# A change to a kernel

A Trainium2 kernel in raw Bass. Each change is traced through the code before it is run; then its result is given, and at the end why.

## The inputs

From the reference program:

~~~python
kernel_name = 'mk_xattn_ffn_d2_seqx_r4_5add20'
~~~

The reference program's inputs, by name, type and shape:

~~~text
x: float32 [4, 512, 256]
ctx_1024: float32 [4, 512, 256]
L0_xattn_W_diff: float32 [256, 256]
L0_xattn_b_diff: float32 [256]
L0_xattn_ln_g: float32 [256]
L0_xattn_ln_b: float32 [256]
L0_xattn_W1: float32 [1024, 256]
L0_xattn_b1: float32 [1024]
L0_xattn_W2: float32 [256, 1024]
L0_xattn_b2: float32 [256]
L0_ffn_W_in: float32 [256, 256]
L0_ffn_b_in: float32 [256]
L0_ffn_W_gate: float32 [256, 8]
L0_ffn_b_gate: float32 [8]
L0_ffn_W1: float32 [8, 256, 1024]
L0_ffn_b1: float32 [8, 1024]
L0_ffn_W2: float32 [8, 1024, 256]
L0_ffn_b2: float32 [8, 256]
L0_ffn_W_out: float32 [256, 256]
L0_ffn_b_out: float32 [256]
L1_xattn_Wq: float32 [256, 256]
L1_xattn_bq: float32 [256]
L1_xattn_Wk: float32 [256, 256]
L1_xattn_bk: float32 [256]
L1_xattn_Wv: float32 [256, 256]
L1_xattn_bv: float32 [256]
L1_xattn_Wo: float32 [256, 256]
L1_xattn_bo: float32 [256]
L1_ffn_w_red: float32 [256, 16]
L1_ffn_wg: float32 [8, 16]
L1_ffn_W1: float32 [8, 256, 512]
L1_ffn_b1: float32 [8, 512]
L1_ffn_W2: float32 [8, 512, 256]
L1_ffn_b2: float32 [8, 256]
~~~

## The kernel

This version passes the check below. Parts that the changes do not touch are left out, as marked.

~~~python
import numpy as np
import concourse.bass as bass
from concourse import mybir
from contextlib import ExitStack
from itertools import islice
F32 = mybir.dt.float32
F32R = mybir.dt.float32r
F16 = mybir.dt.float16
I32 = mybir.dt.int32
U32 = mybir.dt.uint32
ALU = mybir.AluOpType
ACT = mybir.ActivationFunctionType
AX = mybir.AxisListType
NB, TB, P, D = 4, 4, 128, 256
NT = NB * TB
S = 512
# ... lines 17 to 22 left out
NH, HD = 16, 16
# ... lines 24 to 31 left out
    def wait_ge(self, sem, value):
        if value > self.seen.get(sem.name, 0):
            self.eng.wait_ge(sem, value)
            self.seen[sem.name] = value
class Steps:
    def __init__(self, sem):
        self.sem, self.n, self.last = sem, {}, None
# ... lines 39 to 42 left out
class Bank:
    def __init__(self, ap, full, out, use):
        self.ap, self.full, self.out = ap, full, out
        self.mm, self.ev, self.before = (full, use), (out, use), (out, use - 1)
class Ring:
# ... lines 48 to 56 left out
    def rest(self, w):
        assert self.at == self.total, (self.at, self.total)
        for i, (_, _, out) in enumerate(self.banks):
# ... lines 60 to 66 left out
def beside(main, *sides, drain=True):
    due = [0.0] * len(sides)
    for _ in main:
        for i, (side, rate) in enumerate(sides):
# ... lines 71 to 95 left out
def build(nc, a, out):
    ctx = ExitStack()
    with ctx:
        sems = {}
        def sem(name):
            if name not in sems:
                sems[name] = ctx.enter_context(nc.semaphore("s_" + name))
            return sems[name]
# ... lines 104 to 141 left out
        DT = [MZ(f"DT{i}", 128, 2, S) for i in range(2)]
        LT = [MZ(f"LT{i}", 128, 2, S) for i in range(2)]
        ET = [MZ(f"ET{i}", 128, 4, S) for i in range(2)]
# ... lines 145 to 150 left out
        HT = [MZ(f"HT{i}", 128, 2, 2, S, dt=F16) for i in range(2)]
        gt_at = MZ.at
        G32 = [MZ(f"G32_{i}", 128, S) for i in range(2)]
        GT = [MZ(f"GT{i}", 128, 2, S, dt=F16) for i in range(8)]
        FZ = Zone(nc, MZ.at, MZ.end - MZ.at)
        gz = Zone(nc, gt_at, 40 * K)
        KVC = [gz(f"KVC{i}", 128, 2, S) for i in range(2)]
        KHL = [gz(f"KHL{i}", 128, 2, S, dt=F32R) for i in range(2)]
        VAB = gz("VAB", 128, 4, NH, 32)
# ... lines 160 to 163 left out
        SR = [FZ(f"SR{i}", 128, CH) for i in range(2)] + [nc.alloc_sbuf_tensor_at(f"SRs{i}", [128, CH], F32, offset=o) for i, o in enumerate(stage)]
# ... lines 165 to 170 left out
        class Experts:
            def __init__(self, L, starts, hc, n, func, b1, b2, te, rings):
# ... lines 173 to 183 left out
                self.buf = nc.dram_tensor(f"buf{L}", (n * TOK, 2 * D), F16, kind="Internal").ap()
                self.obuf = nc.dram_tensor(f"obuf{L}", (n * TOK, D), F32, kind="Internal").ap()
# ... lines 186 to 206 left out
                self.pf = zone(f"pf{L}", 128, ns, NT)
        R0 = Routing(0, 2, N0, rz0, tei0, pi0)
        GB = [nc.alloc_sbuf_tensor_at(f"GB{i}", [128, 2, D], F32, offset=MZ.start + (32 + 2 * i if i < 8 else 96 + 2 * i) * K) for i in range(NT)]
        cz = Split2(Zone(nc, WA.start, 18 * K), Zone(nc, SZ.start, 16 * K))
        MO = [cz(f"MO{i}", 128, 4, D) for i in range(2)]
        MT = [cz(f"MT{i}", 128, 2, S) for i in range(2)]
        AT = Zone(nc, MZ.start, 128 * K)
        QS = [AT(f"QS{i}", 128, 8, S, dt=F32R) for i in range(3)]
        KS = [AT(f"KS{i}", 128, 8, S, dt=F32R) for i in range(2)]
        VA = [AT(f"VA{i}", 128, 4, NH, 32) for i in range(2)]
        EZ = Split2(Zone(nc, WA.start, 18 * K), Zone(nc, SZ.start, 16 * K))
        EX = [EZ(f"EX{i}", 128, 2, S) for i in range(8)]
        LZ = Zone(nc, bin_off, K)
        ln3 = [stats(LZ, "a0", 4), stats(LZ, "a1", 12)]
        shift = [LZ("shift0", 128, 4), LZ("shift1", 128, 12)]
        MT_off, QHL_off, CX_off = WA.start + 18 * K, AT.at, AT.at + 4 * K
        QHL = [AT("QHL0", 128, 2, S, dt=F32R)]
        CX = AT("CX", 128, 4, D)
        QHL.append(nc.alloc_sbuf_tensor_at("QHL1", [128, 2, S], F32R, offset=AT.at))
        XQ = AT("XQ", 128, 4, D)
        XTR = AT("XTR", 128, 2, S)
        last_zone = AT.at
        MTR = nc.alloc_sbuf_tensor_at("MTR", [128, S], F32R, offset=MT_off)
        AZ = Zone(nc, SZ.start + 16 * K, 3 * K)
        MXB = [AZ(f"MX{i}", 128, 4, NH) for i in range(2)]
# ... lines 232 to 237 stand in the diff
        lgz1, top1, idxu1 = BZ("lgz1", 128, NT, E), BZ("top1", 128, NT, 8), BZ("idxu1", 128, NT, 8)
        scr, pi1 = BZ("scr", 128, NT), BZ("pi1", 128, 1, NT)
        tei1 = [BZ(f"tei1_{i}", 1, N1) for i in range(3)]
        exz = BZ("exz", 128, NT, E)
        lng1 = [stats(BZ, f"g{i}", 4) for i in range(2)]
        rz1 = Zone(nc, CX_off, 4 * K)
        R1 = Routing(1, 1, N1, rz1, tei1, pi1)
        HL1 = nc.alloc_sbuf_tensor_at("HL1", [128, NT, 2 * D], F16, offset=MZ.start + 16 * K)
        VA_off = MZ.start + 80 * K
        SR1 = [nc.alloc_sbuf_tensor_at(f"SR1_{i}", [128, CH], F32, offset=VA_off + 4 * K * i) for i in range(2)]
        SR2 = [nc.alloc_sbuf_tensor_at(f"SR2_{i}", [128, CH], F32, offset=VA_off + 4 * K * i) for i in range(4)]
        XT1 = nc.alloc_sbuf_tensor_at("XT1", [128, 2, S], F32, offset=QHL_off)
        XR1 = nc.alloc_sbuf_tensor_at("XR1", [16, S], F32, offset=MT_off)
        EZ1 = Split2(Zone(nc, WA.start, 18 * K), Zone(nc, SZ.start, 16 * K))
        b2m1 = EZ1("b2m1", 128, E * D)
        E1 = Experts(1, [MZ.start + 32 * K, MZ.start + 48 * K, MZ.start + 64 * K, last_zone], 4, N1, ACT.Gelu, b1m1, b2m1, tei1, EZ1)
        GB1 = [nc.alloc_sbuf_tensor_at(f"GB1_{i}", [128, D], F32, offset=MZ.start + i * K) for i in range(NT)]
        PB = [ctx.enter_context(nc.psum_tensor(f"pb{i}", [128, 1024], F32)) for i in range(4)]
        bank_ap = {i: PB[i // 2][:, i % 2 * 512:i % 2 * 512 + 512] for i in range(8)}
        bank_ap |= {"p0": PB[0][:, :], "p2": PB[1][:, :]}
        xv = a["x"].rearrange("b (t p) d -> b p t d", p=128)
        cv = a["ctx_1024"].rearrange("b (t p) d -> b p t d", p=128)
        ov = out.rearrange("b (t p) d -> p (b t) d", p=128)
        ring_of, uses = {}, {}
        for name, ids, total in (
                ("T", [0, 1], 14 * NB), ("S", [2, 3, 4], 14 * NB), ("Y", [5, 6, 7], 21 * NB + 2),
                ("eX0", [0, 1], N0), ("eU0", [2, 3, 4], 4 * N0), ("eD0", [5, 6, 7], SUB * N0), ("cT", [4, 5], 2 * NB), ("cY", [6, 7], 4 * NB),
                ("M", ["p0", "p2"], (32 + 2 + 4 + 3 + 4) * NB + 7 * (NB - 1) + 1), ("S2", [4, 5, 6], 64 * NB), ("o", [7], 4 * NB), ("R", [4, 5, 6, 7], 7 + 2),
                ("eX1", [0, 1], N1), ("eU1", [2, 3, 4], 2 * N1), ("eD1", [5, 6, 7], SUB * N1)):
            ring_of[name] = ids, [uses.get(BANK[i], 0) for i in ids], total
            for k, i in enumerate(ids):
                uses[BANK[i]] = uses.get(BANK[i], 0) + (total + len(ids) - 1 - k) // len(ids)
        def ring(name):
            return Ring(bank_ap, sem, *ring_of[name])
        def cut(hi, lo, src):
            return [(src[:, c:c + CH], hi[:, c:c + CH], lo[:, c:c + CH]) for c in range(0, hi.shape[1], CH)]
        splits = dict(a=(cut(*W1x, a["W1T"].rearrange("p c n -> p (c n)")) + cut(*W2x, a["W2T"].rearrange("p c n -> p (c n)")), SR0),
                      m=(cut(E0.w1h, E0.w1l, a["w1m0"]), SR), p=(cut(E0.w2h, E0.w2l, a["w2m0"]), SRW),
                      n=(cut(E1.w1h, E1.w1l, a["w1m1"]), SR1), o=(cut(E1.w2h, E1.w2l, a["w2m1"]), SR2))
        chunk_dma, chunk_at, slot_of, loaded_chunks, split_chunks = {}, {}, {}, {}, 0
        for tag in "ampno":
            chunks, bufs = splits[tag]
            chunk_at[tag] = split_chunks
            for i in range(len(chunks)):
                slot = slot_of[tag, i] = ("p" if tag == "p" else "w") + str(i % len(bufs))
                loaded_chunks[slot] = loaded_chunks.get(slot, 0) + 16
                chunk_dma[tag, i] = (sem("d_" + slot), loaded_chunks[slot])
            split_chunks += len(chunks)
        def hi_token(tag, i):
            return sem("w_hi"), chunk_at[tag] + i + 1
        def lo_token(tag, i=-1):
            return sem("w_lo"), chunk_at[tag] + (i if i >= 0 else len(splits[tag][0]) - 1) + 1
# ... lines 290 to 296 stand in the diff
        def nop(*_):
            return iter(())
        def skip_split(tag):
            yield from pause(1 + 2 * len(splits[tag][0]))
        def order(p):
            p["start"]()
            kvs = chain(*[p["kv"](b) for b in range(NB)])
            h0 = chain(p["pre"](0), p["s_exp"](0))
            p["kv_load"](0)
            next(h0)
            p["kv_load"](1)
            p["loads1"]()
            sp0 = p["split"]("a")
            next(sp0)
            p["loads2"]()
            beside(h0, (kvs, 1.0), drain=False)
            for b in range(NB):
                weave(chain(p["pre"](b + 1), p["s_exp"](b + 1)) if b + 1 < NB else None, p["rest"](b),
                      p["mlp"](b - 1) if b else kvs, None if b else sp0, p["moe_pre"](b - 2) if b >= 2 else None)
                if b == 0:
                    p["kv_done"]()
                if b == 2:
                    p["zero_rows"]()
            p["stage1_done"]()
            sp1 = p["split"]("m")
# ... lines 322 to 368 left out
        def sync_program(sync):
            w = Waits(sync)
            n = {}
            bO, M, S2, s2 = ring("o"), ring("M"), ring("S2"), []
            def load(name, o, i):
                n[name] = n.get(name, 0) + 16
                return sync.dma_start(o, i).then_inc(sem("d_" + name), 16)
            def start():
# ... lines 377 to 380 left out
                for i, name in enumerate(["L0_xattn_ln_g", "L0_xattn_ln_b", "L0_xattn_b_diff", "L0_xattn_b2", "L0_ffn_b_out",
# ... lines 382 to 441 left out
            def experts(M, deep):
# ... lines 443 to 445 left out
                ob_ = M.obuf.rearrange("(j s p) d -> j p s d", p=128, s=SUB)
                w.wait_ge(sem(f"d_sc{L}"), 16 * (2 - L) * NT)
                def fetch(j):
                    if j < M.n:
                        if j >= 2:
                            w.wait_ge(*eX.take().ev)
                        load(f"ex{j % 2}", M.xr[j % 2][:, :, :], bv_[j])
                def store(j):
                    for s in range(SUB):
                        w.wait_ge(*eD.take().ev)
                    load(f"eo{j % 2}", ob_[j], M.ob[j % 2][:, :, :])
                fetch(0)
                fetch(1)
                for j in range(M.n):
                    fetch(j + 2)
                    if deep and j:
                        store(j - 1)
                    if not deep:
                        store(j)
                if deep:
                    store(M.n - 1)
            def qprep(b):
                yield from pause(5)
                for c in range(2):
                    M.take()
# ... lines 471 to 485 stand in the diff
                for c in range(2):
                    w.wait_ge(sem(f"d_kw{c}"), 16 * (b + 1))
                if b >= 2:
                    for k in s2[64 * (b - 2) + 32 * half + 29:64 * (b - 2) + 32 * half + 32]:
                        w.wait_ge(*k.ev)
                sv = kd[b].rearrange("q (j r b) c n -> j q r (b c) n", j=2, r=16)
                for j in range(2):
                    for g, x in enumerate((0, 1, 0)):
                        r0 = 64 * j + 16 * g
                        load(f"ks{b % 2}{half}", KS[b % 2][r0:r0 + 16, sl, :].bitcast(F32), sv[j, x][:, sl])
            def load_v(b):
                w.wait_ge(sem("d_vw"), 16 * (b + 1))
                if b >= 2:
                    w.wait_ge(bO.banks[0][2], bO.base[0] + 4 * (b - 1))
                load(f"va{b % 2}", VA[b % 2][:, :, :, :], vd[b])
                yield
            def clear(i):
                w.wait_ge(sem("rows"), 1)
                for j in range(2):
                    load(f"one{i}", KS[i][64 * j + 48:64 * j + 49, :, :].bitcast(F32),
                         MTR[64:65, :].bitcast(F32).unsqueeze(1).to_broadcast([1, 8, S]))
                load_half(i, 0)
                load_half(i, 1)
                weave(load_v(i))
            def maxima(b, ahead=None):
                for half in range(2):
                    for t in range(4):
                        if ahead is not None and (half, t) == (1, 3):
                            load_half(ahead, 0)
                        for _ in range(4):
                            M.skip(1)
# ... lines 517 to 525 stand in the diff
                load("we", b1m1[:, :], a["b1m1"])
                load("we", wred[:, :, :], a["wred"])
                load("we", wg8[:, :], a["L1_ffn_wg"])
            def attend(b, tails):
                def tail():
                    yield from pause(4)
                    M.skip(1)
                    yield from pause(GAP + 1)
                    for c in range(2):
                        M.take()
                        yield from pause(GAP)
                    for t in range(4):
                        M.take()
                        yield from pause(2)
                for n in range(32):
                    s2.extend([S2.take(), S2.take()])
                    yield
                    if n in (12, 20, 28):
                        M.skip(1)
                    yield
                tails[b] = tail() if b < NB - 1 else pause(24)
            def gate(b):
                yield from pause(GAP)
                for n in (GAP, GAP, GAP + 1):
                    M.skip(1)
                    yield from pause(n)
# ... lines 552 to 568 left out
        def tensor_program(pe):
            w = Waits(pe)
            T, Sx, Y, psum_m = ring("T"), ring("S"), ring("Y"), ring("M")
            o, cT, cY, S2, R = ring("o"), ring("cT"), ring("cY"), ring("S2"), ring("R")
            et, lt = {}, {}
            def transpose4(r, tiles):
                k = r.take()
                w.wait_ge(*k.before)
                for i, t in enumerate(tiles):
# ... lines 578 to 591 left out
            def s_exp(b):
                w.wait_ge(*lt[b].ev)
# ... lines 594 to 601 left out
            def rest(b):
                w.wait_ge(*et[b].ev)
# ... lines 604 to 606 left out
                for t in range(4):
# ... lines 608 to 613 left out
                    if t % 2 == 1:
                        yield
                        for tt in (t - 1, t):
                            kt = T.take()
                            w.wait_ge(*kt.before)
                            w.wait_ge(*us[tt].ev)
# ... lines 620 to 624 left out
                            w.wait_ge(*kt.ev)
# ... lines 626 to 634 left out
            def mlp(b):
# ... lines 636 to 638 left out
                for hc in range(8):
# ... lines 640 to 642 left out
                    for n, (wt, i, c) in enumerate(seq):
# ... lines 644 to 648 left out
                for t in range(4):
                    k = Y.take()
                    w.wait_ge(*k.before)
                    for hc in range(8):
                        w.wait_ge(sem("g_lo"), 8 * b + hc + 1)
                        for n, (i, x) in enumerate(((0, 0), (0, 1), (1, 0))):
# ... lines 655 to 659 left out
            def project(r, src, wi, c):
                k = r.take()
                w.wait_ge(*k.before)
                for kk in range(2):
                    ins = pe.matmul(k.ap[:, 0:S], Wqkv[:, wi, kk, c * 128:(c + 1) * 128], src[:, kk, :], start=kk == 0, stop=kk == 1)
# ... lines 665 to 678 left out
            def moe_pre(b):
# ... lines 680 to 686 left out
                w.wait_ge(*kx.ev)
# ... lines 688 to 695 left out
                w.wait_ge(*kh.ev)
# ... lines 697 to 699 left out
                w.wait_ge(*kx.ev)
# ... lines 701 to 720 left out
            def experts(M, deep):
# ... lines 722 to 726 left out
                def load(j):
                    k = eX.take()
                    w.wait_ge(*k.before)
                    w.wait_ge(sem("idh"), 1)
                    w.wait_ge(*tile_dma("x", L, j))
                    kh = k.ap.bitcast(F16).rearrange("p (c n) -> p c n", c=4)
                    for s in range(SUB):
                        for c in range(4):
                            ins = pe.transpose(kh[:, c, s * 128:(s + 1) * 128], M.xr[j % 2][:, s, c * 128:(c + 1) * 128], identh[:, :])
                    ins.then_inc(k.full, 1)
                    return k
                def up(j, kx):
# ... lines 739 to 742 left out
                    w.wait_ge(*kx.ev)
                    for g in range(hc_n // 2):
                        k = eU.take()
                        w.wait_ge(*k.before)
                        for h2 in range(2):
                            hc = 2 * g + h2
                            seq = [(M.w1h, c, c) for c in range(2)] + [(M.w1h, c, 2 + c) for c in range(2)] + [(M.w1l, c, c) for c in range(2)]
                            for i, (wt, c, xc) in enumerate(seq):
# ... lines 751 to 784 left out
            def combine(b):
# ... lines 786 to 790 left out
                w.wait_ge(*k.ev)
# ... lines 792 to 799 left out
            def qprep(b):
# ... lines 801 to 806 left out
                w.wait_ge(*k.ev)
# ... lines 808 to 810 left out
            def maxima(b, ahead=None):
                for half in range(2):
                    w.wait_ge(*q_loaded(b))
                    w.wait_ge(sem(f"d_ks{b % 2}{half}"), 96 * (b // 2 + 1))
                    for t in range(4):
                        for s in range(4 * half, 4 * half + 4):
                            k = psum_m.take()
                            w.wait_ge(*k.before)
                            for j in range(2):
                                ins = pe.matmul(k.ap[:, j * S:(j + 1) * S], QS[b % 3][64 * j:64 * j + 48, s, t * 128:(t + 1) * 128],
# ... lines 821 to 824 left out
                    w.wait_ge(*k.ev)
                    transpose4(psum_m, [MXB[b % 2][:, t, 8 * half:8 * half + 8] for t in range(4)])
                    yield
            def attend(b, tails):
                box = {}
                def av(q):
                    g, kc = divmod(q, 4)
                    if kc == 0:
                        box["o"] = o.take()
                        w.wait_ge(*box["o"].before)
                        w.wait_ge(sem(f"d_va{b % 2}"), 16 * (b // 2 + 1))
                    m = 32 * b + 2 * q
                    for k in exps[2 * m:2 * m + 4]:
                        w.wait_ge(*k.ev)
                    for i in range(4):
                        ins = pe.matmul(box["o"].ap[32 * i:32 * i + 32, :], VA[b % 2][:, kc, 4 * g + i, :], EX[(m + i // 2) % len(EX)][:, i % 2, :],
                                        start=kc == 0, stop=kc == 3)
                    ins.then_inc(box["o"].full if kc == 3 else sem("av"), 1)
                    if kc == 3:
                        box[g] = box["o"]
                def norm(g, r):
                    w.wait_ge(*box[g].ev)
                    k = r.take()
                    w.wait_ge(*k.before)
                    for t in range(4):
                        ins = pe.transpose(k.ap[:, t * 128:(t + 1) * 128], OS[g % 2][:, t * 128:(t + 1) * 128], ident[:, :])
                    ins.then_inc(k.full, 1)
                    return k
# ... lines 853 to 859 stand in the diff
                        pe.matmul(k.ap, KS[b % 2][64 * j:64 * j + 49, s, kc * 128:(kc + 1) * 128], QS[b % 3][64 * j:64 * j + 49, s, :],
                                  start=True, stop=True).then_inc(k.full, 1)
                        exps.append(k)
                    yield
                    if n in (12, 20, 28):
                        norm((n - 12) // 8, psum_m)
                    if n % 2 and n >= 3:
                        av((n - 3) // 2)
                    yield
                if b == NB - 1:
                    S2.rest(w)
                def tail():
                    r = R if b == NB - 1 else psum_m
                    av(15)
                    yield
                    yield from pause(3)
                    k = norm(3, r)
                    yield from pause(GAP + 1)
                    w.wait_ge(*k.ev)
                    cx = CX[:, :, :].rearrange("p a n -> p (a n)").rearrange("p (t d) -> p t d", t=4)
                    ks = []
                    for c in range(2):
                        ks.append(transpose4(r, [cx[:, t, c * 128:(c + 1) * 128] for t in range(4)]))
                        yield from pause(GAP)
                    for t in range(4):
                        k = r.take()
                        w.wait_ge(*k.before)
                        for c in range(2):
                            w.wait_ge(*ks[c].ev)
# ... lines 889 to 898 left out
            def gate(b):
# ... lines 900 to 904 left out
                w.wait_ge(*kx.ev)
                k = psum_m.take()
                w.wait_ge(*k.before)
                for c in range(2):
                    ins = pe.matmul(k.ap[0:16, 0:S], wred[:, c, :], XT1[:, c, :], start=c == 0, stop=c == 1)
# ... lines 910 to 912 left out
                w.wait_ge(*k.ev)
# ... lines 914 to 925 left out
        def scalar_program(act):
            w = Waits(act)
            T, Sx, Y, psum_m = ring("T"), ring("S"), ring("Y"), ring("M")
            o, cT, S2, R = ring("o"), ring("cT"), ring("S2"), ring("R")
            def bank(x):
                return x[:, 0:S]
# ... lines 932 to 1002 left out
            def split(tag):
# ... lines 1004 to 1013 left out
                for i, (_, hi, _) in enumerate(chunks):
# ... lines 1015 to 1018 left out
            def moe_pre(b):
# ... lines 1020 to 1028 left out
                w.wait_ge(*kh.ev)
# ... lines 1030 to 1048 left out
                    reg = act.value_load(M.te[1][0:1, j:j + 1].bitcast(I32), min_val=0, max_val=(E - 1) * hc_n)
                    for g in range(hc_n // 2):
                        x = j * (hc_n // 2) + g
                        k = eU.take()
                        w.wait_ge(*k.mm)
                        w.wait_ge(sem(f"mid{L}"), max(x - 1, 0))
                        for h2 in range(2):
                            ins = act.activation(M.m32[x % 2][:, h2, :], k.ap[:, h2 * TOK:(h2 + 1) * TOK], M.func,
                                                 bias=M.b1[:, bass.ds(reg + 2 * g + h2, 1)], scale=1.0 / WS)
                        ins.then_inc(k.out, 1)
                    eD.skip(SUB)
                if L == 0:
                    eD.rest(w)
            def combine(b):
                yield
                for t in range(4):
                    tt = 4 * b + t
                    w.wait_ge(sem(f"d_g{b}"), 8 * 16)
                    w.wait_ge(sem("ww"), 1)
                    act.activation(MO[b % 2][:, t, :], GB[tt][:, 0, :], ACT.Copy, scale=ww[:, 0, tt:tt + 1]).then_inc(sem("mo_a"), 1)
                    if t % 2:
                        yield
                for c in range(2):
                    read_out(cT, MT[b % 2][:, c, :])
                yield
# ... lines 1074 to 1081 stand in the diff
                    ins = act.activation(XQ[:, t, :], X[:, 4 * b + t, :], ACT.Identity, scale=nt[:, at + t:at + t + 1], bias=sh[:, at + t:at + t + 1])
                ins.then_inc(sem("xq"), 1)
                yield from pause(5)
                for c in range(2):
                    read_out(psum_m, XTR[:, c, :], view=bank)
                    yield from pause(GAP)
# ... lines 1088 to 1093 stand in the diff
                for half in range(2):
                    for _ in range(16):
                        psum_m.skip(1)
                        yield
                        yield
                    psum_m.skip(1)
                    yield
            def attend(b, tails):
                for n in range(32):
                    m = 32 * b + n
                    if m >= len(EX):
                        w.wait_ge(*av_token(m - len(EX)))
                    for i in range(2):
                        k = S2.take()
                        w.wait_ge(*k.mm)
                        act.activation(EX[m % len(EX)][:, i, :], k.ap, ACT.Exp, scale=0.25).then_inc(k.out, 1)
                    yield
                    if n in (10, 18, 26):
                        read_out(o, OS[(n - 10) // 8 % 2][:, :])
                    if n in (12, 20, 28):
                        psum_m.skip(1)
                    yield
                def tail():
                    r = R if b == NB - 1 else psum_m
                    yield
                    read_out(o, OS[1][:, :])
                    yield from pause(3)
                    r.skip(1)
                    yield from pause(GAP + 1)
                    for c in range(2):
                        if c and b == NB - 1:
                            r.skip(1)
                        else:
                            read_out(r, XTR[:, c, :], view=bank)
                        yield from pause(GAP)
                    for t in range(4):
                        r.skip(1)
                        yield from pause(2)
# ... lines 1132 to 1139 stand in the diff
                k = psum_m.take()
                w.wait_ge(sem("xg"), b + 1)
                act.activation(HL1[:, 4 * b:4 * b + 4, 0:D], XQ[:, :, :], ACT.Copy).then_inc(sem("x_hi1"), 1)
                yield
                w.wait_ge(*k.mm)
                act.activation(XR1[:, :], k.ap[0:16, 0:S], ACT.Copy).then_inc(k.out, 1)
                yield from pause(GAP)
                psum_m.skip(1)
                yield
                yield from pause(GAP)
            order(dict(start=nop, kv_load=nop, loads1=nop, loads2=nop, pre=pre, s_exp=s_exp, rest=rest, mlp=mlp, kv=kv, split=split,
                       moe_pre=moe_pre, kv_done=nop, zero_rows=nop, stage1_done=nop, mlp_done=nop, route=route, route_done=nop, experts=experts,
                       combine_begin=nop, combine=combine, clear=nop, norms=nop, qprep=qprep, load_half=nop,
                       load_v=lambda b: pause(1), maxima=maxima, attend_loads=nop, attend=attend, wg_norm=lambda: psum_m.skip(1), gate=gate,
                       attend_done=nop, finish=nop))
        def vector_program(v):
            w, c = Waits(v), Steps(sem)
            T, Sx, Y, psum_m = ring("T"), ring("S"), ring("Y"), ring("M")
            cY, R = ring("cY"), ring("R")
            def rsqrt(x, n, tmp, parts=128):
                y, i1, t1, hv = (tmp[0:parts, k * n:(k + 1) * n] for k in range(4))
                w.wait_ge(*c.last)
                v.tensor_single_scalar(i1.bitcast(I32), x.bitcast(I32), 1, ALU.logical_shift_right).then_inc(*c.up("v"))
                v.tensor_scalar(hv, x, -0.5, None, ALU.mult, ALU.bypass)
                w.wait_ge(*c.last)
# ... lines 1165 to 1172 left out
            def ln_stats(tiles, of, ready=None):
                st, mv, ve, tmp = of
                for i, t in enumerate(tiles):
# ... lines 1176 to 1233 left out
            def rest(b):
                i, q, z = b % 2, Q[b % 3], UZ
                w.wait_ge(sem("qb"), b + 1)
                for t in range(4):
# ... lines 1238 to 1243 left out
                    if t % 2 == 1:
                        yield
                        for tt in (t - 1, t):
# ... lines 1247 to 1250 left out
                            f_done[tt] = ky.ev
# ... lines 1252 to 1258 left out
                for cc in range(2):
                    k = T.take()
                    w.wait_ge(*k.mm)
                    v.tensor_scalar(z[:, :, cc * 128:(cc + 1) * 128], k.ap.rearrange("p (t n) -> p t n", t=4), pp[:, cc:cc + 1], pp[:, 2 + cc:3 + cc],
                                    ALU.mult, ALU.add).then_inc(k.out, 1)
                w.wait_ge(*k.ev)
                zc = z[:, :, :].rearrange("p t (c n) -> p c t n", c=2)
                hi = HT[b % 2][:, 0, :, :].rearrange("p c (t n) -> p c t n", t=4)
                for cc in range(2):
                    ins = v.tensor_copy(hi[:, cc], zc[:, cc])
                ins.then_inc(*c.up("h_hi"))
                yield
            def mlp(b):
                q = Q[b % 3]
                if b == 0:
                    for cc in range(2):
                        w.wait_ge(sem(f"d_kw{cc}"), 16 * NB)
                    w.wait_ge(sem("d_vw"), 16 * NB)
                for hc in range(8):
                    k = Sx.take()
                    w.wait_ge(*k.ev)
# ... lines 1280 to 1283 left out
                for t in range(4):
# ... lines 1285 to 1287 left out
                    o.append(k.ev)
# ... lines 1289 to 1299 left out
            def kv(b):
                for cc in range(2):
                    k = Sx.take()
                    w.wait_ge(sem("k_hi"), 2 * b + cc + 1)
                    w.wait_ge(sem(f"d_kw{cc}"), 16 * b)
                    v.scalar_tensor_tensor(out=KHL[cc][:, 1, :], in0=k.ap, scalar=pp[:, 14 + cc:15 + cc], in1=KHL[cc][:, 0, :].bitcast(F32),
# ... lines 1306 to 1314 left out
            def split(tag):
# ... lines 1316 to 1319 left out
                for i, (_, hi, lo) in enumerate(chunks):
# ... lines 1321 to 1324 left out
            def moe_pre(b):
# ... lines 1326 to 1346 left out
                w.wait_ge(*k.ev)
# ... lines 1348 to 1357 left out
            def route(r):
# ... lines 1359 to 1393 left out
                w.wait_ge(*k2.ev)
                cur = r.tot
                for i, sh in enumerate((1, 2, 4, 8)):
# ... lines 1397 to 1407 left out
                for i, sh in enumerate((1, 2, 4)):
# ... lines 1409 to 1420 left out
                for i, f in enumerate((2 * hc * 128, hc, D)):
# ... lines 1422 to 1427 left out
                w.wait_ge(*k1.ev)
# ... lines 1429 to 1438 left out
            def experts(M, deep):
# ... lines 1440 to 1444 left out
                def load(j):
                    k = eX.take()
                    w.wait_ge(*k.mm)
                    v.tensor_copy(M.xt[j % 2][:, :, :], k.ap.bitcast(F16).rearrange("p (c n) -> p c n", c=4)).then_inc(k.out, 1)
                def up(j):
                    for g in range(hc_n // 2):
# ... lines 1451 to 1453 left out
                        w.wait_ge(*k.ev)
# ... lines 1455 to 1477 left out
            def combine_begin():
                for j in (N0 - 2, N0 - 1):
                    w.wait_ge(*tile_dma("o", 0, j))
                v.memset(MTR[64:65, :].bitcast(F32), 1.0).then_inc(*c.up("rows"))
            def combine(b):
# ... lines 1483 to 1487 left out
                                           op0=ALU.mult, op1=ALU.add).then_inc(*c.up("mo"))
                    if t % 2:
                        yield
                yield
                w.wait_ge(sem("xo"), b + 1)
                for t in range(4):
                    k = cY.take()
                    w.wait_ge(*k.mm)
                    v.tensor_tensor(X[:, 4 * b + t, :], k.ap[:, 0:D], X[:, 4 * b + t, :], ALU.add).then_inc(k.out, 1)
                    x2_done[4 * b + t] = k.ev
                    if t % 2:
                        yield
            x2_done, x3_done = {}, {}
            def norms(bs):
                ts = [4 * b + t for b in bs for t in range(4)]
                of, sh = ln3[bs[0] > 0], shift[bs[0] > 0]
                sc = ln_stats([X[:, t, :] for t in ts], of, [x2_done[t] for t in ts])
                for i, (m, r) in enumerate(sc):
                    ins = v.scalar_tensor_tensor(out=sh[:, i:i + 1], in0=m, scalar=-1.0, in1=r, op0=ALU.mult, op1=ALU.mult)
                ins.then_inc(*c.up("ln3"))
            def qprep(b):
                yield from pause(5)
                for cc in range(2):
                    psum_m.take()
                    yield from pause(GAP)
# ... lines 1513 to 1520 stand in the diff
            def maxima(b, ahead=None):
                mx = MXB[b % 2]
                for half in range(2):
                    for t in range(4):
                        for s in range(4 * half, 4 * half + 4):
                            k = psum_m.take()
                            w.wait_ge(*k.mm)
                            v.tensor_reduce(mx[:, t, 2 * s:2 * s + 2], k.ap.rearrange("p (j n) -> p j n", j=2), AX.X, ALU.max).then_inc(k.out, 1)
                            yield
# ... lines 1530 to 1536 stand in the diff
                cxv = CX[:, :, :].rearrange("p a n -> p (a n)").rearrange("p (t h d) -> p t h d", t=4, h=NH)
                def norm(g, r):
                    k, rc = r.take(), RC[g % 2]
                    w.wait_ge(*k.mm)
                    kv_ = k.ap[:, 0:S].rearrange("p (t j x) -> p t j x", t=4, j=4)
                    v.reciprocal(rc[:, :, :, 0], kv_[:, :, :, 16]).then_inc(*c.up("v"))
                    w.wait_ge(*c.last)
                    v.tensor_tensor(cxv[:, :, 4 * g:4 * g + 4, :], kv_[:, :, :, 0:16], rc[:, :, :, :].to_broadcast([128, 4, 4, 16]),
                                    ALU.mult).then_inc(k.out, 1)
                for n in range(32):
                    yield
                    if n in (12, 20, 28):
                        norm((n - 12) // 8, psum_m)
                    yield
                def tail():
                    r = R if b == NB - 1 else psum_m
                    yield
                    yield from pause(3)
                    norm(3, r)
                    yield from pause(GAP + 1)
                    for cc in range(2):
                        k = r.take()
                        if cc and b == NB - 1:
                            w.wait_ge(*k.mm)
                            v.tensor_copy(XTR[:, cc, :], k.ap).then_inc(k.out, 1)
                        yield from pause(GAP)
                    w.wait_ge(sem("xbo"), b + 1)
                    for t in range(4):
                        k = r.take()
                        w.wait_ge(*k.mm)
                        v.tensor_tensor(X[:, 4 * b + t, :], k.ap[:, 0:D], X[:, 4 * b + t, :], ALU.add).then_inc(k.out, 1)
                        x3_done[4 * b + t] = k.ev
                        yield from pause(2)
                tails[b] = tail()
            def wg_norm():
                w.wait_ge(sem("d_we"), 3 * 16)
                v.tensor_tensor(wgt[:, 0:16], wg8[:, :], wg8[:, :], ALU.mult).then_inc(*c.up("v"))
                w.wait_ge(*c.last)
                v.tensor_reduce(wgt[:, 16:17], wgt[:, 0:16], AX.X, ALU.add).then_inc(*c.up("v"))
                rsqrt(wgt[:, 16:17], 1, wgt[:, 20:24], parts=E)
                w.wait_ge(*c.last)
                v.tensor_tensor(wgt[:, 17:18], wgt[:, 16:17], wgt[:, 20:21], ALU.mult).then_inc(*c.up("v"))
                w.wait_ge(*c.last)
                v.tensor_scalar(wgt[:, 17:18], wgt[:, 17:18], 1e-4, None, ALU.max, ALU.bypass).then_inc(*c.up("v"))
                w.wait_ge(*c.last)
                v.reciprocal(wgt[:, 18:19], wgt[:, 17:18]).then_inc(*c.up("v"))
                w.wait_ge(*c.last)
                v.tensor_scalar(wgt[:, 32:48], wg8[:, :], wgt[:, 18:19], None, ALU.mult, ALU.bypass).then_inc(*c.up("wgn"))
                k = psum_m.take()
                w.wait_ge(*k.mm)
# ... lines 1587 to 1593 stand in the diff
                ins.then_inc(*c.up("xg"))
                yield from pause(GAP)
                for cc in range(2):
                    psum_m.take()
                    yield from pause(GAP)
                psum_m.take()
                yield
                yield from pause(GAP)
                k = psum_m.take()
                yield
                w.wait_ge(*k.mm)
                v.tensor_copy(lgz1[:, 4 * b:4 * b + 4, :], k.ap[:, 0:4 * E].rearrange("p (t e) -> p t e", e=E)).then_inc(k.out, 1)
                w.wait_ge(*k.ev)
                for t in range(4 * b, 4 * b + 4):
                    ins = v.max(top1[:, t, :], lgz1[:, t, :])
                ins.then_inc(*c.up("v"))
                w.wait_ge(*c.last)
                for t in range(4 * b, 4 * b + 4):
                    ins = v.max_index(idxu1[:, t, :].bitcast(U32), top1[:, t, :], lgz1[:, t, :])
                ins.then_inc(*c.up("top1"))
                yield from pause(GAP)
            def finish():
                for t in range(NT):
                    w.wait_ge(sem(f"d_g{t // 4}"), (8 + 4) * 16)
                    ins = v.scalar_tensor_tensor(out=X[:, t, :], in0=GB1[t][:, :], scalar=scr[:, t:t + 1], in1=X[:, t, :], op0=ALU.mult, op1=ALU.add)
# ... lines 1619 to 1625 left out
        def pool_program(pool):
            w = Waits(pool)
            Sx, Y = ring("S"), ring("Y")
# ... lines 1629 to 1671 left out
            def kv(b):
                for c in range(2):
                    k = Sx.take()
                    w.wait_ge(*k.ev)
# ... lines 1676 to 1681 left out
                w.wait_ge(*k.ev)
# ... lines 1683 to 1698 left out
                w.wait_ge(sem(f"x_lo{L}"), NB)
                rows, buf = (HL, E0.buf) if L == 0 else (HL1, E1.buf)
                for t in range(NT):
                    for s in range(r.ns):
                        pool.indirect_dma_start(out=buf, out_offset=bass.IndirectOffsetOnAxis(ap=r.pi[:, s, t:t + 1].bitcast(U32), axis=0),
                                                in_=rows[:, t, :], in_offset=None).then_inc(sem(f"d_sc{L}"), 16)
                if L == 0:
                    for b in range(NB):
                        x = X[:, 4 * b:4 * b + 4, :]
                        pool.tensor_tensor(x, x, bout.unsqueeze(1).to_broadcast([128, 4, D]), ALU.add).then_inc(sem("xo"), 1)
            def gather(obuf, pi, s, t, dst):
                pool.indirect_dma_start(out=dst, out_offset=None, in_=obuf,
                                        in_offset=bass.IndirectOffsetOnAxis(ap=pi[:, s, t:t + 1].bitcast(U32), axis=0)).then_inc(sem(f"d_g{t // 4}"), 16)
            def combine(b):
                for j in (N0 - 2, N0 - 1):
                    w.wait_ge(*tile_dma("o", 0, j))
                for t in range(4 * b, 4 * b + 4):
                    for s in range(2):
                        gather(E0.obuf, pi0, s, t, GB[t][:, s, :])
                yield
                yield from pause(5)
            def qprep(b):
                yield from pause(5 + 2 * GAP)
                x = X[:, 4 * b:4 * b + 4, :]
                w.wait_ge(sem("xq"), b + 1)
# ... lines 1724 to 1729 stand in the diff
            def gate(b):
                yield from pause(3 * GAP)
                w.wait_ge(sem("x_hi1"), b + 1)
                hs = HL1[:, 4 * b:4 * b + 4, :]
                pool.tensor_tensor(hs[:, :, D:2 * D], XQ[:, :, :], hs[:, :, 0:D], ALU.subtract).then_inc(sem("x_lo1"), 1)
                yield from pause(2 * GAP + 2)
            def finish():
                for j in (N1 - 2, N1 - 1):
                    w.wait_ge(*tile_dma("o", 1, j))
                for t in range(NT):
                    gather(E1.obuf, pi1, 0, t, GB1[t][:, :])
            order(dict(start=nop, kv_load=nop, loads1=nop, loads2=nop, pre=pre, s_exp=s_exp, rest=rest, mlp=mlp, kv=kv, split=skip_split,
                       moe_pre=moe_pre, kv_done=nop, zero_rows=nop, stage1_done=nop, mlp_done=nop, route=route, route_done=nop, experts=lambda *_: None,
                       combine_begin=nop, combine=combine, clear=nop, norms=nop, qprep=qprep, load_half=nop,
                       load_v=lambda b: pause(1), maxima=lambda b, ahead=None: pause(66), attend_loads=nop, attend=attend, wg_norm=nop, gate=gate,
                       attend_done=nop, finish=finish))
        block = ctx.enter_context(nc.Block())
        block.sync(sync_program)
        block.gpsimd(pool_program)
        block.scalar(scalar_program)
        block.vector(vector_program)
        block.tensor(tensor_program)
def layouts(v):
    f = np.float32
    c = np.ascontiguousarray
# ... lines 1755 to 1782 left out
    d["ctxT"] = c(v["ctx_1024"].reshape(NB, S, 2, 128).transpose(0, 3, 2, 1))
# ... lines 1784 to 1792 left out
def kernel(**inputs):
# ... lines 1794 to 1797 left out
    aps = {n: nc.dram_tensor("in_" + n, x.shape, mybir.dt.from_np(x.dtype), kind="ExternalInput").ap()
           for n, x in arrays.items()}
    out = nc.dram_tensor("out_0", (NB, S, D), F32, kind="ExternalOutput").ap()
# ... lines 1801 to 1803 left out
~~~

## The check

Each version is built for the chip and then run in the instruction-level simulator with its race detector on. The run must end, and the outputs must be finite and agree with the reference within bounds. A version can fail by a data race, a semaphore race, a deadlock, NaN or inf, wrong values, a read of memory that it has not written, or a refusal by the build. The simulator fills memory that was never written with NaN and refuses most reads of bytes that still belong to an earlier tile.

## Change 1, to the kernel above

~~~diff
--- before.py
+++ after.py
@@ -232,6 +232,8 @@
         RC = [AZ(f"RC{i}", 128, 4, 4, 1) for i in range(2)]
         OS = [nc.alloc_sbuf_tensor_at(f"OS{i}", [128, S], F32, offset=o) for i, o in enumerate((Win_off, Wout_off))]
         kd = nc.dram_tensor("kd", (NB, 2, 128, 2, S), F32, kind="Internal").ap()
+        qd = nc.dram_tensor("qd", (NB, 2, 128, 2, S), F32, kind="Internal").ap()
+        md = nc.dram_tensor("md", (NB, NH, S), F32, kind="Internal").ap()
         vd = nc.dram_tensor("vd", (NB, 128, 4, NH, 32), F32, kind="Internal").ap()
         BZ = Zone(nc, bc_off, 5 * K)
         b1m1, wgT, wgt = BZ("b1m1", 128, 32), BZ("wgT", 16, E), BZ("wgt", E, 64)
@@ -290,7 +292,7 @@
         def tile_dma(what, L, j):
             return sem(f"d_e{what}{j % 2}"), 16 * (j // 2 + 1 + (0, (N0 + 1 - j % 2) // 2)[L])
         def q_loaded(b):
-            return sem(f"d_qs{b % 2}"), 768 * (b // 2 + 1)
+            return sem(f"d_qs{b % 2}"), 96 * (b // 2 + 1)
         def av_token(m):
             n = m // 2
             return (sem("mm_7"), ring_of["o"][1][0] + n // 4 + 1) if n % 4 == 3 else (sem("av"), n // 4 * 3 + n % 4 + 1)
@@ -471,15 +473,7 @@
                     yield from pause(GAP)
                 for c in range(2):
                     w.wait_ge(*M.take().ev)
-                    if b == 3:
-                        for k in s2[61:64]:
-                            w.wait_ge(*k.ev)
-                    for j in range(2):
-                        for g, x in enumerate((0, 0, 1)):
-                            for i in range(4):
-                                r0 = 64 * j + 16 * g
-                                load(f"qs{b % 2}", QS[b % 3][r0:r0 + 16, 2 * i + c, :].bitcast(F32),
-                                     QHL[c][64 * j + i:64 * j + 64:4, x, :].bitcast(F32))
+                    load(f"qw{c}", qd[b].rearrange("q p c n -> p q c n")[:, :, c, :], QHL[c][:, :, :].bitcast(F32))
                     yield from pause(GAP)
             def load_half(b, half):
                 sl = slice(4 * half, 4 * half + 4)
@@ -517,9 +511,11 @@
                             yield
                             yield
                     w.wait_ge(*M.take().ev)
-                    for h in range(8):
-                        r0 = 64 * (h % 2) + 48
-                        load("qm", QS[b % 3][r0:r0 + 1, 4 * half + h // 2, :].bitcast(F32), MTR[h:h + 1, :].bitcast(F32))
+                    load("md", md[b][8 * half:8 * half + 8], MTR[0:8, :].bitcast(F32))
+                    w.wait_ge(sem("d_md"), n["md"])
+                    for j in range(2):
+                        load("qm", QS[b % 3][64 * j + 48:64 * j + 49, 4 * half:4 * half + 4, :].bitcast(F32),
+                             md[b].rearrange("(s j) n -> j s n", j=2)[j:j + 1, 4 * half:4 * half + 4])
                     yield
             def attend_loads():
                 w.wait_ge(sem("xo"), NB)
@@ -853,7 +849,7 @@
                 w.wait_ge(sem(f"d_one{b % 2}"), 32)
                 for n in range(32):
                     g, kc, s = n // 8, n % 8 // 2, n // 8 * 2 + n % 2
-                    w.wait_ge(sem("d_qm"), 128 * (2 * b + g // 2 + 1))
+                    w.wait_ge(sem("d_qm"), 32 * (2 * b + g // 2 + 1))
                     for j in range(2):
                         k = S2.take()
                         w.wait_ge(*k.before)
@@ -1074,8 +1070,7 @@
                 yield from pause(2)
             def qprep(b):
                 w.wait_ge(sem("ln3"), 2 if b else 1)
-                if b:
-                    w.wait_ge(*q_loaded(b - 1))
+                w.wait_ge(sem("d_qw1"), 16 * b)
                 at = 4 * (b - 1) if b else 0
                 mv, nt, sh = ln3[b > 0][1], ln3[b > 0][3], shift[b > 0]
                 for t in range(4):
@@ -1088,6 +1083,7 @@
                 for c in range(2):
                     k = psum_m.take()
                     w.wait_ge(*k.mm)
+                    w.wait_ge(sem(f"d_qw{c}"), 16 * b)
                     act.activation(QHL[c][:, 0, :], k.ap[:, 0:S], ACT.Identity, bias=pp[:, 12 + c:13 + c]).then_inc(sem("q_hi"), 1)
                     yield from pause(GAP)
             def maxima(b, ahead=None):
@@ -1132,8 +1128,8 @@
                 tails[b] = tail()
             def gate(b):
                 yield from pause(GAP)
-                w.wait_ge(*q_loaded(NB - 1))
-                w.wait_ge(sem("d_qm"), 128 * 2 * NB)
+                w.wait_ge(sem("d_qw0"), 16 * NB)
+                w.wait_ge(sem("d_md"), 16 * 2 * NB)
                 for c in range(2):
                     read_out(psum_m, XT1[:, c, :], view=bank)
                     yield from pause(GAP)
@@ -1513,8 +1509,7 @@
                 for cc in range(2):
                     k = psum_m.take()
                     w.wait_ge(sem("q_hi"), 2 * b + cc + 1)
-                    if b:
-                        w.wait_ge(*q_loaded(b - 1))
+                    w.wait_ge(sem(f"d_qw{cc}"), 16 * b)
                     v.scalar_tensor_tensor(out=QHL[cc][:, 1, :], in0=k.ap[:, 0:S], scalar=pp[:, 12 + cc:13 + cc], in1=QHL[cc][:, 0, :].bitcast(F32),
                                            op0=ALU.add, op1=ALU.subtract).then_inc(k.out, 1)
                     yield from pause(GAP)
@@ -1530,7 +1525,7 @@
                             yield
                     k = psum_m.take()
                     w.wait_ge(*k.mm)
-                    w.wait_ge(sem("d_qm"), 128 * (2 * b + half))
+                    w.wait_ge(sem("d_md"), 16 * (2 * b + half))
                     v.tensor_scalar(MTR[0:8, :], k.ap[0:8, 0:S], -1.0, None, ALU.mult, ALU.bypass).then_inc(k.out, 1)
                     yield
             def attend(b, tails):
@@ -1587,7 +1582,7 @@
                 v.tensor_copy(wgT[:, :], k.ap[0:16, 0:E]).then_inc(k.out, 1)
             def gate(b):
                 sc = ln_stats([X[:, 4 * b + t, :] for t in range(4)], lng1[b % 2], [x3_done[4 * b + t] for t in range(4)])
-                w.wait_ge(*q_loaded(NB - 1))
+                w.wait_ge(sem("d_qw1"), 16 * NB)
                 w.wait_ge(sem("x_lo1"), b)
                 for t in range(4):
                     ins = v.tensor_scalar(XQ[:, t, :], X[:, 4 * b + t, :], *sc[t], ALU.subtract, ALU.mult)
@@ -1724,6 +1719,15 @@
                 w.wait_ge(sem("d_wp"), 8 * 16)
                 pool.tensor_tensor(x, x, bo.unsqueeze(1).to_broadcast([128, 4, D]), ALU.add).then_inc(sem("xbo"), 1)
                 yield from pause(2 * GAP)
+                for c in range(2):
+                    w.wait_ge(sem(f"d_qw{c}"), 16 * (b + 1))
+                if b == 3:
+                    w.wait_ge(*av_token(31))
+                sv = qd[b].rearrange("q (j r b) c n -> j q r (b c) n", j=2, r=16)
+                for j in range(2):
+                    for g, x in enumerate((0, 0, 1)):
+                        r0 = 64 * j + 16 * g
+                        pool.dma_start(QS[b % 3][r0:r0 + 16, :, :].bitcast(F32), sv[j, x]).then_inc(sem(f"d_qs{b % 2}"), 16)
             def attend(b, tails):
                 tails[b] = pause(24)
                 yield from pause(64)
~~~

### Trace

1. Hunks in the diff's order.
 - H1 adds DRAM scratch `qd` (NB,2,128,2,S) and `md` (NB,NH,S).
 - H2 changes `q_loaded` from 768 to 96 per use of `d_qs{b % 2}`.
 - H3 (sync `qprep`) removes 48 SBUF-to-SBUF loads and the `s2[61:64]` wait. It adds one store per c into `qd` on `d_qw{c}`.
 - H4 (sync `maxima`) replaces 8 row loads per half by a store to `md`, a wait on `d_md`, and two loads on `d_qm`.
 - H5 (PE `attend`) waits `d_qm` at 32 per half instead of 128.
 - H6 and H7 (ACT `qprep`) wait on `d_qw1` and `d_qw{c}` at 16*b.
 - H8 (ACT `gate`) waits `d_qw0` and `d_md`.
 - H9 (DVE `qprep`) waits `d_qw{cc}`.
 - H10 (DVE `maxima`) waits `d_md` where it waited `d_qm`.
 - H11 (DVE `gate`) waits `d_qw1`.
 - H12 (pool `qprep`) issues six loads from `qd` into `QS[b % 3]` on `d_qs{b % 2}`.

2. Shapes of the `qd` round trip. The store view is `p q c n` sliced at c, giving [128,2,512], the shape of `QHL[c][:, :, :]`. The read view splits p = 64j + 4r + b and merges (b c). Strides are 1024 for b and 512 for c, so the merge is legal and gives slot 2b + c. The removed code put `QHL[c][64 * j + i:64 * j + 64:4, x, :]` at slot `2 * i + c`, which is the same element. The x order (0,0,1) is kept. Each destination is 16 partitions by [8,512], with partitions in dim 0. The layout holds.

3. Count of `d_qs`. Two j times three g is 6 DMAs, or 96, per b. b=0 and b=2 use `d_qs0` at 96 and 192; b=1 and b=3 use `d_qs1` likewise. This agrees with `96 * (b // 2 + 1)`. For b+2 to overlap b, pool would have to pass `d_qw` for b+2, which follows PE's projection for b+2. Where PE's `maxima(b)` stands before that is in left-out lines of `order`, so no fault is shown here.

4. Does the pool read `qd` before it is written? `w.wait_ge(sem(f"d_qw{c}"), 16 * (b + 1))` covers both c, with one DMA per c and b. The store follows `M.take().ev`, raised by DVE after its lo write, and DVE had waited `q_hi`. Both halves of QHL are final before the store.

5. Reuse of QHL. ACT waits `d_qw{c}` at 16*b before writing hi, and DVE does the same for lo. `QHL1` and `XQ` share an offset, so ACT's early write of XQ must wait for the previous `qw1` store; `w.wait_ge(sem("d_qw1"), 16 * b)` does that. At b=0 the wait is for 0 and there is no earlier store. In `gate`, XT1 lies on QHL0 (`d_qw0` at 64), XQ on QHL1 (`d_qw1` at 64), and XR1 on MTR (`d_md` at 128, eight stores). All three overlays are covered.

6. Reuse of `QS[0]` at b=3. The removed sync wait covered S2 tokens 61 to 63. Pool now waits `av_token(31)`: n = 15, n % 4 = 3, so `mm_7` at base + 4, the end of `av(15)` of attend(0). That PE step waits `exps[60:64]` events, so the score matmuls reading QS[0] are finished. Row 48 is written by sync's qm loads, which no longer have their own s2 wait in `qprep`. They follow M's event, which follows PE's `w.wait_ge(*q_loaded(b))`, which follows the pool's wait. The chain is intact.

7. Could the pool wait for ever? `av(15)` is the first action of tail(0). Attend(1) needs the single `o` bank after it, so it cannot be far behind. The weaving that places qprep(3) beside it is left out. The printed lines show no cycle.

8. Shapes of the `md` round trip. `MTR[0:8]` goes to heads 8*half to 8*half+7. The read takes head = 2s + j into partition 64j + 48, slot s, as [1,4,512]. The old h % 2 and h // 2 mapping is the same. Sync waits `n["md"]` before the read. The Trainium skill's DMA page requires exactly such a completion wait between dependent DMAs, and it is present.

9. Reuse of MTR. DVE waits `d_md` at 16*(2b + half) before overwriting rows 0 to 7. Earlier stores number 2b + half, so the bytes are safe. The count also resolves for `d_md` itself: one store is outstanding at a time.

10. What else did the removed `d_qm` wait in DVE do? Before, DVE waited `128 * (2 * b + half)` ahead of MTR, so every qm load of the previous half had completed before the next half's data existed. Two halves of qm loads were never in flight together. Now for b=0:
 - half 0: `md` store, `d_md` at 16, then qm loads A and B (16 each).
 - half 1: DVE waits `d_md` at 16, already met, and writes MTR; sync stores, waits `d_md` at 32, then issues qm loads C and D.

 No printed line between B and C waits on `d_qm`.

11. Who waits on `d_qm`? Only PE: attend(0) at n=0 waits 32, and from n=16 waits 64. The intended meaning of 32 is A and B. With A to D in flight, 32 can also be reached by part of A and B with part of C and D.

12. Might queue order close this? All four come from sync, and the `md` store of half 1 is issued after A and B. The skill's DMA page says completion is not FIFO per issuing engine, and that two DMAs in flight sharing one semaphore can let the earlier wait pass too soon. It adds that on HWDGE the unused engines' counts are posted at once. These one-row loads have at most four entries in the slowest non-unit dim if carried as written, so C and D could add counts early. The wait for the `md` store at 32 is a wait on `d_md`, not on `d_qm`.

13. Might PE's wait come before C is issued? C follows the half 1 transposes of `maxima(0)` on PE, while attend(0) reads the half 1 rows only from n=16. Nothing printed makes sync wait for PE's 32 before issuing C. The pattern repeats: half 0 of b+1 can overlap half 1 of b against the wait at 32*(2b+2).

14. Weighing. The copies, layouts, totals and overlays agree. The weak place is `d_qm`: its former one-half-at-a-time discipline lived in the DVE wait that moved to `d_md`. The forecast is a semaphore race on `d_qm`, first met at the wait for 32. A pass would need the next half's loads to be ordered after PE's wait or after the increments that it counts. A data race on row 48 of QS is the same fault seen from the memory side.

Verdict before the run: it fails with a semaphore race (chance of passing: 27 in 100).

### Result

The version failed with a semaphore race.

~~~text
SemaphoreRace: SP (I-646) increments semaphore 164:s_d_qm from 96 to 112 and is not ordered after PE (I-16569)'s wait for it >= 96, which can be met by SP (I-630) (incremented it to 80), SP (I-631) (incremented it to 96) and also by SP (I-631) (incremented it to 96) and this update: on hardware the wait may pass after either.
~~~

## Trying a fix

Steps 10 to 13 found it: PE's 96 is `32 * (2 * b + g // 2 + 1)` at b=1, g=0; I-630 and I-631 are half 0's loads, I-646 half 1's first. Sync's `maxima` must wait on `d_qm` before each half's loads.

~~~diff
--- before.py
+++ after.py
@@ -514,4 +514,5 @@
                     load("md", md[b][8 * half:8 * half + 8], MTR[0:8, :].bitcast(F32))
                     w.wait_ge(sem("d_md"), n["md"])
+                    w.wait_ge(sem("d_qm"), 32 * (2 * b + half))
                     for j in range(2):
                         load("qm", QS[b % 3][64 * j + 48:64 * j + 49, 4 * half:4 * half + 4, :].bitcast(F32),
~~~

The new wait asks for 96 before half 1 of b=1, so I-646 follows both increments that PE counted; every other half gets the same order. It counts only loads that sync has already issued, so it adds no cycle. The other new counters look ordered through DVE's `d_qw` waits and sync's `d_md` waits. A hidden fault could remain in pool's `d_qs` loads, whose place depends partly on left-out lines. Chance of passing: 84 in 100.

The patched version passed the check.

The pass confirms that sync's wait on `d_qm` removes the reported race with no deadlock in the simulator; the patched version was not run on a chip. It cures the fault: a half's loads are issued after the earlier ones have landed. It adds a wait to sync's queue, which holds sync's later loads until it is met. "must wait" is too strong: DVE's `d_qm` wait put back with 32 in place of 128 would give the same order, and a semaphore of its own for each half of each b would keep the counts apart without it.

## Why change 1 failed

The deciding rule is the Trainium skill's DMA page's: DMAs in flight on one semaphore can satisfy a wait before the earlier one lands. In the first kernel, DVE's `w.wait_ge(sem("d_qm"), 128 * (2 * b + half))` before writing `MTR` kept halves apart.

If the access patterns are carried as written, k is 4 and each load posts 12 counts at once (not run).

The trace in hindsight. Steps 10 to 13 decided it. Step 14 is false in "first met at the wait for 32": the message names the wait for 96, at b=1, half 0 against half 1. Why 32 was not reported is not shown. The result settles step 12's question about queue order for the checker. The doubts in steps 3 and 7, which rested on left-out lines of `order`, are settled for the simulator by the patched version, which keeps those lines.

To carry over. When a buffer's reuse wait is moved to a new semaphore, check whether the old wait also kept successive DMA batches on the old semaphore apart; if it did, and nothing else orders the next batch after the cumulative wait or after the increments that this wait counts, the wait can be met in part by the next batch's increments.
